# Edge-row loads of layers 1, 2 and 3: issued first in each pipeline trip, with deeper row and edge-feature rings

A Trainium2 kernel in raw Bass, reviewed for correctness before it was run.

## The reference

~~~python
import numpy as np
import jax
import jax.numpy as jnp
def _softmax(x, axis=-1):
    return jax.nn.softmax(x, axis=axis)
def _gelu(x):
    return jax.nn.gelu(x, approximate=True)
def _silu(x):
    return jax.nn.silu(x)
def _sigmoid(x):
    return jax.nn.sigmoid(x)
def _layernorm(x, axis=-1, eps=1e-05):
    m = jnp.mean(x, axis=axis, keepdims=True)
    v = jnp.var(x, axis=axis, keepdims=True)
    return (x - m) / jnp.sqrt(v + eps)
def _scatter_add(tgt, idx, src, axis=0):
    return tgt.at[idx].add(src)
def _segment_sum(src, seg, n):
    return jax.ops.segment_sum(src, seg, n)
kernel_name = 'mk_gnn_resnorm_d4_gnn_r32_29bca6'
def setup_inputs(seed: int=0):
    np.random.seed(seed)
    _w = jnp.asarray
    def _rec_inputs():
        import jax
        import jax.numpy as jnp
        _gk = jax.random.key(seed)
        x = -0.0003713 + 1 * jax.random.normal(jax.random.fold_in(_gk, 1), (3125, 128), jnp.float32)
        src = jax.random.randint(jax.random.fold_in(_gk, 2), (100000,), 0, 3125, jnp.int32)
        dst = jnp.minimum((3125 * jax.random.uniform(jax.random.fold_in(_gk, 3), (100000,)) ** 2.0).astype(jnp.int32), 99999)
        _o = jnp.argsort(dst, stable=True)
        src = src[_o]
        dst = dst[_o]
        edge_attr_32 = 0.000189758 + 1.00013 * jax.random.normal(jax.random.fold_in(_gk, 12), (100000, 32), jnp.float32)
        edge_attr_64 = -5.3897e-05 + 0.999841 * jax.random.normal(jax.random.fold_in(_gk, 13), (100000, 64), jnp.float32)
        edge_weight = -0.000414295 + 0.999828 * jax.random.normal(jax.random.fold_in(_gk, 15), (100000,), jnp.float32)
        return (x, src, dst, edge_attr_32, edge_attr_64, edge_weight)
    x, src, dst, edge_attr_32, edge_attr_64, edge_weight = _rec_inputs()
    def _L0_gnn_setup():
        import jax, jax.numpy as jnp
        import numpy as np
        N = 3125
        E = 12500
        ND = 128
        ED = 64
        HD = 128
        EPS = 1e-05
        def _layernorm(x, g, b):
            m = x.mean(-1, keepdims=True)
            v = ((x - m) ** 2).mean(-1, keepdims=True)
            return (x - m) / jnp.sqrt(v + EPS) * g + b
        key = jax.random.key(seed)
        ks = jax.random.split(key, 16)
        def lin(k, fi, fo):
            s = 1.0 / np.sqrt(fi)
            kw, kb = jax.random.split(k)
            return (jax.random.uniform(kw, (fi, fo), jnp.float32, -s, s), jax.random.uniform(kb, (fo,), jnp.float32, -s, s))
        msg_w1, msg_b1 = lin(ks[3], 2 * ND + ED, HD)
        msg_w2, msg_b2 = lin(ks[4], HD, HD)
        upd_w1, upd_b1 = lin(ks[5], ND + HD, HD)
        upd_w2, upd_b2 = lin(ks[6], HD, ND)
        return {'node_feats': jax.random.normal(ks[0], (N, ND), jnp.float32), 'edge_feats': jax.random.normal(ks[1], (E, ED), jnp.float32), 'edge_index': jax.random.randint(ks[2], (2, E), 0, N, dtype=jnp.int32), 'msg_w1': msg_w1, 'msg_b1': msg_b1, 'ln1_g': jnp.ones((HD,), jnp.float32), 'ln1_b': jnp.zeros((HD,), jnp.float32), 'msg_w2': msg_w2, 'msg_b2': msg_b2, 'upd_w1': upd_w1, 'upd_b1': upd_b1, 'ln2_g': jnp.ones((HD,), jnp.float32), 'ln2_b': jnp.zeros((HD,), jnp.float32), 'upd_w2': upd_w2, 'upd_b2': upd_b2}
    _L0_gnn_all = _L0_gnn_setup()
    _L0_gnn_in = {k: v for k, v in _L0_gnn_all.items() if k in ('msg_w1', 'msg_b1', 'ln1_g', 'ln1_b', 'msg_w2', 'msg_b2', 'upd_w1', 'upd_b1', 'ln2_g', 'ln2_b', 'upd_w2', 'upd_b2')}
    del _L0_gnn_all
    def _L1_gnn_setup():
        import jax, jax.numpy as jnp
        import numpy as np
        N_NODES = 3125
        N_EDGES = 50000
        D_FEAT = 128
        key = jax.random.key(seed)
        k1, k2, k3, k4 = jax.random.split(key, 4)
        feat = jax.random.normal(k1, (N_NODES, D_FEAT), dtype=jnp.float32)
        edge_weight = jax.random.normal(k2, (N_EDGES,), dtype=jnp.float32)
        beta = jnp.ones((1,), dtype=jnp.float32)
        eps = jnp.zeros((1,), dtype=jnp.float32)
        src = jax.random.randint(k3, (N_EDGES,), 0, N_NODES, dtype=jnp.int64)
        dst = jax.random.randint(k4, (N_EDGES,), 0, N_NODES, dtype=jnp.int64)
        return {'feat': feat, 'edge_weight': edge_weight, 'beta': beta, 'eps': eps, 'src': src, 'dst': dst}
    _L1_gnn_all = _L1_gnn_setup()
    _L1_gnn_in = {k: v for k, v in _L1_gnn_all.items() if k in ('beta', 'eps')}
    del _L1_gnn_all
    def _L2_gnn_setup():
        import jax, jax.numpy as jnp
        import numpy as np
        N_NODES = 3125
        N_EDGES = 50000
        IN_DIM = 128
        OUT_DIM = 128
        EDGE_DIM = 32
        EPS = 1e-05
        def _layernorm(h, gamma, beta):
            mu = jnp.mean(h, axis=-1, keepdims=True)
            var = jnp.var(h, axis=-1, keepdims=True)
            return (h - mu) * jax.lax.rsqrt(var + EPS) * gamma + beta
        key = jax.random.key(seed)
        ks = jax.random.split(key, 10)
        hid = OUT_DIM * 2
        x = jax.random.normal(ks[0], (N_NODES, IN_DIM), dtype=jnp.float32)
        edge_index = jax.random.randint(ks[1], (2, N_EDGES), 0, N_NODES, dtype=jnp.int64)
        edge_attr = jax.random.normal(ks[2], (N_EDGES, EDGE_DIM), dtype=jnp.float32)
        W1 = jax.random.normal(ks[3], (IN_DIM + EDGE_DIM, hid), dtype=jnp.float32) / np.sqrt(IN_DIM + EDGE_DIM)
        b1 = jnp.zeros((hid,), jnp.float32)
        g1 = jnp.ones((hid,), jnp.float32)
        be1 = jnp.zeros((hid,), jnp.float32)
        W2 = jax.random.normal(ks[4], (hid, OUT_DIM), dtype=jnp.float32) / np.sqrt(hid)
        b2 = jnp.zeros((OUT_DIM,), jnp.float32)
        Wu = jax.random.normal(ks[5], (IN_DIM + OUT_DIM, OUT_DIM), dtype=jnp.float32) / np.sqrt(IN_DIM + OUT_DIM)
        bu = jnp.zeros((OUT_DIM,), jnp.float32)
        gu = jnp.ones((OUT_DIM,), jnp.float32)
        beu = jnp.zeros((OUT_DIM,), jnp.float32)
        return {'x': x, 'edge_index': edge_index, 'edge_attr': edge_attr, 'W1': W1, 'b1': b1, 'g1': g1, 'be1': be1, 'W2': W2, 'b2': b2, 'Wu': Wu, 'bu': bu, 'gu': gu, 'beu': beu}
    _L2_gnn_all = _L2_gnn_setup()
    _L2_gnn_in = {k: v for k, v in _L2_gnn_all.items() if k in ('W1', 'b1', 'g1', 'be1', 'W2', 'b2', 'Wu', 'bu', 'gu', 'beu')}
    del _L2_gnn_all
    def _L3_gnn_setup():
        import jax, jax.numpy as jnp
        import numpy as np
        N_NODES = 10000
        N_EDGES = 20000
        IN_CH = 128
        OUT_CH = 128
        key = jax.random.key(seed)
        k1, k2, k3, k4 = jax.random.split(key, 4)
        x = jax.random.normal(k1, (N_NODES, IN_CH), dtype=jnp.float32)
        edge_index = jax.random.randint(k2, (2, N_EDGES), 0, N_NODES, dtype=jnp.int64)
        bound = 1.0 / np.sqrt(2 * IN_CH)
        W = jax.random.uniform(k3, (OUT_CH, 2 * IN_CH), dtype=jnp.float32, minval=-bound, maxval=bound)
        b = jax.random.uniform(k4, (OUT_CH,), dtype=jnp.float32, minval=-bound, maxval=bound)
        return {'x': x, 'W': W, 'b': b, 'edge_index': edge_index}
    _L3_gnn_all = _L3_gnn_setup()
    _L3_gnn_in = {k: v for k, v in _L3_gnn_all.items() if k in ('W', 'b')}
    del _L3_gnn_all
    return {'x': x, 'src': src, 'dst': dst, 'edge_attr_32': edge_attr_32, 'edge_attr_64': edge_attr_64, 'edge_weight': edge_weight, 'L0_gnn_msg_w1': _L0_gnn_in['msg_w1'], 'L0_gnn_msg_b1': _L0_gnn_in['msg_b1'], 'L0_gnn_ln1_g': _L0_gnn_in['ln1_g'], 'L0_gnn_ln1_b': _L0_gnn_in['ln1_b'], 'L0_gnn_msg_w2': _L0_gnn_in['msg_w2'], 'L0_gnn_msg_b2': _L0_gnn_in['msg_b2'], 'L0_gnn_upd_w1': _L0_gnn_in['upd_w1'], 'L0_gnn_upd_b1': _L0_gnn_in['upd_b1'], 'L0_gnn_ln2_g': _L0_gnn_in['ln2_g'], 'L0_gnn_ln2_b': _L0_gnn_in['ln2_b'], 'L0_gnn_upd_w2': _L0_gnn_in['upd_w2'], 'L0_gnn_upd_b2': _L0_gnn_in['upd_b2'], 'L1_gnn_beta': _L1_gnn_in['beta'], 'L1_gnn_eps': _L1_gnn_in['eps'], 'L2_gnn_W1': _L2_gnn_in['W1'], 'L2_gnn_b1': _L2_gnn_in['b1'], 'L2_gnn_g1': _L2_gnn_in['g1'], 'L2_gnn_be1': _L2_gnn_in['be1'], 'L2_gnn_W2': _L2_gnn_in['W2'], 'L2_gnn_b2': _L2_gnn_in['b2'], 'L2_gnn_Wu': _L2_gnn_in['Wu'], 'L2_gnn_bu': _L2_gnn_in['bu'], 'L2_gnn_gu': _L2_gnn_in['gu'], 'L2_gnn_beu': _L2_gnn_in['beu'], 'L3_gnn_W': _L3_gnn_in['W'], 'L3_gnn_b': _L3_gnn_in['b']}
def reference(x, src, dst, edge_attr_32, edge_attr_64, edge_weight, L0_gnn_msg_w1, L0_gnn_msg_b1, L0_gnn_ln1_g, L0_gnn_ln1_b, L0_gnn_msg_w2, L0_gnn_msg_b2, L0_gnn_upd_w1, L0_gnn_upd_b1, L0_gnn_ln2_g, L0_gnn_ln2_b, L0_gnn_upd_w2, L0_gnn_upd_b2, L1_gnn_beta, L1_gnn_eps, L2_gnn_W1, L2_gnn_b1, L2_gnn_g1, L2_gnn_be1, L2_gnn_W2, L2_gnn_b2, L2_gnn_Wu, L2_gnn_bu, L2_gnn_gu, L2_gnn_beu, L3_gnn_W, L3_gnn_b):
    import jax
    import jax.numpy as jnp
    def _L0_gnn_ref(node_feats, edge_feats, edge_index, msg_w1, msg_b1, ln1_g, ln1_b, msg_w2, msg_b2, upd_w1, upd_b1, ln2_g, ln2_b, upd_w2, upd_b2):
        import jax, jax.numpy as jnp
        import numpy as np
        N = 3125
        E = 12500
        ND = 128
        ED = 64
        HD = 128
        EPS = 1e-05
        def _layernorm(x, g, b):
            m = x.mean(-1, keepdims=True)
            v = ((x - m) ** 2).mean(-1, keepdims=True)
            return (x - m) / jnp.sqrt(v + EPS) * g + b
        src, tgt = (edge_index[0], edge_index[1])
        src_bi = jnp.concatenate([src, tgt], 0)
        tgt_bi = jnp.concatenate([tgt, src], 0)
        ef_bi = jnp.concatenate([edge_feats, edge_feats], 0)
        mi = jnp.concatenate([node_feats[src_bi], node_feats[tgt_bi], ef_bi], 1)
        h = jax.nn.relu(_layernorm(mi @ msg_w1 + msg_b1, ln1_g, ln1_b)) @ msg_w2 + msg_b2
        agg = jax.ops.segment_sum(h, tgt_bi, num_segments=node_feats.shape[0])
        ui = jnp.concatenate([node_feats, agg], 1)
        upd = jax.nn.relu(_layernorm(ui @ upd_w1 + upd_b1, ln2_g, ln2_b)) @ upd_w2 + upd_b2
        return node_feats + upd
    def _L1_gnn_ref(feat, edge_weight, beta, eps, src, dst):
        import jax, jax.numpy as jnp
        import numpy as np
        N_NODES = 3125
        N_EDGES = 50000
        D_FEAT = 128
        n = feat.shape[0]
        norm = jnp.sqrt(jnp.sum(feat * feat, axis=-1, keepdims=True))
        norm_h = feat / jnp.maximum(norm, 1e-12)
        e = beta[0] * edge_weight
        seg_max = jax.ops.segment_max(e, src, num_segments=n)
        p = jnp.exp(e - seg_max[src])
        seg_sum = jax.ops.segment_sum(p, src, num_segments=n)
        p = p / seg_sum[src]
        msg = norm_h[src] * p[:, None]
        agg = jax.ops.segment_sum(msg, dst, num_segments=n)
        return (1.0 + eps[0]) * feat + agg
    def _L2_gnn_ref(x, edge_index, edge_attr, W1, b1, g1, be1, W2, b2, Wu, bu, gu, beu):
        import jax, jax.numpy as jnp
        import numpy as np
        N_NODES = 3125
        N_EDGES = 50000
        IN_DIM = 128
        OUT_DIM = 128
        EDGE_DIM = 32
        EPS = 1e-05
        def _layernorm(h, gamma, beta):
            mu = jnp.mean(h, axis=-1, keepdims=True)
            var = jnp.var(h, axis=-1, keepdims=True)
            return (h - mu) * jax.lax.rsqrt(var + EPS) * gamma + beta
        row, col = (edge_index[0], edge_index[1])
        msg_in = jnp.concatenate([x[row], edge_attr], axis=-1)
        h = msg_in @ W1 + b1
        h = jax.nn.gelu(_layernorm(h, g1, be1), approximate=False)
        msg = h @ W2 + b2
        agg = jax.ops.segment_sum(msg, col, num_segments=x.shape[0])
        u = jnp.concatenate([x, agg], axis=-1) @ Wu + bu
        u = jax.nn.gelu(_layernorm(u, gu, beu), approximate=False)
        return u + x
    def _L3_gnn_ref(x, W, b, edge_index):
        import jax, jax.numpy as jnp
        import numpy as np
        N_NODES = 10000
        N_EDGES = 20000
        IN_CH = 128
        OUT_CH = 128
        src, dst = (edge_index[0], edge_index[1])
        x_i = x[dst]
        x_j = x[src]
        feat = jnp.concatenate([x_i, x_j - x_i], axis=-1)
        msg = feat @ W.T + b
        out = jax.ops.segment_max(msg, dst, num_segments=x.shape[0])
        return jnp.where(jnp.isfinite(out), out, 0.0)
    edge_index = jnp.stack([src, dst])
    x = _layernorm(x + _L0_gnn_ref(x, edge_attr_64, edge_index, L0_gnn_msg_w1, L0_gnn_msg_b1, L0_gnn_ln1_g, L0_gnn_ln1_b, L0_gnn_msg_w2, L0_gnn_msg_b2, L0_gnn_upd_w1, L0_gnn_upd_b1, L0_gnn_ln2_g, L0_gnn_ln2_b, L0_gnn_upd_w2, L0_gnn_upd_b2), axis=-1)
    x = _layernorm(x + _L1_gnn_ref(x, edge_weight, L1_gnn_beta, L1_gnn_eps, src, dst), axis=-1)
    x = _layernorm(x + _L2_gnn_ref(x, edge_index, edge_attr_32, L2_gnn_W1, L2_gnn_b1, L2_gnn_g1, L2_gnn_be1, L2_gnn_W2, L2_gnn_b2, L2_gnn_Wu, L2_gnn_bu, L2_gnn_gu, L2_gnn_beu), axis=-1)
    x = _layernorm(x + _L3_gnn_ref(x, L3_gnn_W, L3_gnn_b, edge_index), axis=-1)
    return x
_drawn_inputs = setup_inputs
def setup_inputs(seed=0):
    import zlib
    import numpy as np
    out = dict(_drawn_inputs(seed))
    spreads = {'L0_gnn_ln1_g': (1.0, 0.2),
     'L0_gnn_ln1_b': (0.0, 0.411),
     'L0_gnn_ln2_g': (1.0, 0.2),
     'L0_gnn_ln2_b': (0.0, 0.363),
     'L2_gnn_b1': (0.0, 0.1),
     'L2_gnn_g1': (1.0, 0.2),
     'L2_gnn_be1': (0.0, 0.1),
     'L2_gnn_b2': (0.0, 0.1),
     'L2_gnn_bu': (0.0, 0.8),
     'L2_gnn_gu': (1.0, 0.2),
     'L2_gnn_beu': (0.0, 0.1)}
    factors = {'edge_attr_64': 3.768,
     'edge_weight': 6.197,
     'L0_gnn_msg_b1': 4.205,
     'L0_gnn_upd_b1': 55.77}
    for name, (base, spread) in spreads.items():
        noise = np.random.default_rng([zlib.crc32(name.encode()), seed]).standard_normal(out[name].shape)
        drawn = base * np.exp(spread * noise) if base else spread * noise
        out[name] = jnp.asarray(drawn.astype(out[name].dtype))
    for name, factor in factors.items():
        out[name] = (out[name] * factor).astype(out[name].dtype)
    return out
~~~

## The kernel before

This version passed the check below.

Parts that the change does not touch are left out, as marked.

~~~python
import concourse.bass as bass
from concourse import mybir
from contextlib import ExitStack
P = 128
N = 3125
NBLK = 25
NPAD = NBLK * P
DUMMY = NPAD - 1
E = 100000
NCH = 784
EP = NCH * P
CB = 4
NBAT = NCH // CB
NG = NBAT // 2
GE = 2 * CB * P
TR = NPAD + P
KT = 4
XW = 132
SUB = 28
NSAMP = NCH * P // SUB
BIG = 3.0e38
MASK = 2.0 ** 120
MAGIC = float(0x5f3759df)
EPS = 1e-5
# ... lines 25 to 27 left out
ALU = mybir.AluOpType
ACT = mybir.ActivationFunctionType
AX = mybir.AxisListType.X
class Queues:
# ... lines 32 to 38 left out
    def sem(self, name):
        s = self.ctx.enter_context(self.nc.semaphore(name))
# ... lines 41 to 55 left out
    def op(self, eng, fn, *after):
# ... lines 57 to 61 left out
        return (name, self.count[name])
    def dma(self, eng, name, fn, *after):
        self.wait(eng, after)
        self.count[name] += 16
# ... lines 66 to 112 left out
def build(nc, A, out):
    with ExitStack() as ctx:
        Q = Queues(nc, ctx)
        op, dma = Q.op, Q.dma
        def sb(name, shape, dt=F32):
            return ctx.enter_context(nc.sbuf_tensor(name, [P] + shape, dt))
        def dram(name, shape, dt=F32):
            return nc.dram_tensor(name, shape, dt).ap()
        AW = 40400
        arena = Arena(sb("arena", [AW]), AW)
        PS = ctx.enter_context(nc.psum_tensor("PS", [P, 4096], F32))
        def bank(i, n=512):
            return PS[:, 512 * i:512 * i + n]
        ident = sb("ident", [P])
# ... lines 127 to 189 left out
        def step(eng, fn):
            state["last"] = op(eng, fn, state["last"])
            return state["last"]
        def load(fns, eng="sp", sem=s_ld):
            for fn in fns:
                tok = dma(eng, sem, fn, state["last"])
# ... lines 196 to 217 left out
        PN = PS[:, 0:NPAD].rearrange("p (b f) -> p b f", f=P)
# ... lines 219 to 298 left out
        def gather(sems, b, T, idx, dst, *after):
# ... lines 300 to 304 left out
            return tok
        def pipeline(stages):
            last = max(lag for lag, _ in stages)
            for i in range(NBAT + last):
# ... lines 309 to 323 left out
        def grow(v, g):
            return row(v[g * GE:(g + 1) * GE], GE)
        def backend(b, nh, psT, psB, s, Ob, H, rowsR, after_T, op0, op1, init, srcs=None):
            g, h0 = b // 2, (b % 2) * CB * P
            kr = rowsR[g % len(rowsR)][:, h0:h0 + CB * P]
# ... lines 329 to 333 left out
            put("scan", b, op("dve", scan, after_T, g0("kR", g), g0("scan", b - 1), g0("B", b - 2)))
        def backend2(b, nh, psB, s, Ob, H):
            def B(e):
                for c in range(CB):
# ... lines 338 to 344 left out
            put("so", b, dma("sp", o_sem[b % 3], lambda e: e.dma_start(
                H[b * CB * P:(b + 1) * CB * P, :].rearrange("(c p) f -> p c f", p=P), Ob[b % 3]), g0("O", b)))
        def rows_load(b, rowsR, R, n=4):
            if b % 2 == 0:
                g = b // 2
# ... lines 350 to 354 left out
        def sort_by_destination(dI, dFt, sFt, wI, dPf):
            L = Queues(nc, ctx, "f_")
# ... lines 357 to 361 left out
            KW = EP // 8
# ... lines 363 to 396 left out
            J = 14
            FW = 99
            R = [arena.get(J, FW) for _ in range(2)]
            O = [arena.get(J * P) for _ in range(2)]
# ... lines 401 to 449 left out
        def edge_lists():
# ... lines 451 to 475 left out
            step("dve", lambda e: e.tensor_reduce(small[:, 0, 0:1], kt, AX, ALU.add))
            step("pe", lambda e: e.matmul(PS[:, 0:1], onesF[:, :], small[:, 0, 0:1], start=True, stop=True))
            step("dve", lambda e: e.tensor_copy(flag[:, 1:2], PS[:, 0:1]))
            mark = arena.at
# ... lines 480 to 500 left out
            for k in range(KT):
                dma("sp", s_init, lambda e, k=k: e.dma_start(
                    tabs[k].rearrange("(p r) c -> p (r c)", p=P), zero[:, 0:TR // P * XW]), state["last"])
            load([
                lambda e: e.dma_start(dF.rearrange("(p j) -> p j", j=NCH), dFt),
                lambda e: e.dma_start(sF.rearrange("(p j) -> p j", j=NCH), sFt),
                lambda e: e.dma_start(wF.rearrange("(p j) -> p j", j=NCH), wI),
                lambda e: e.dma_start(keepR.rearrange("(p j) -> p j", j=NCH), kb),
                lambda e: e.dma_start(negR.rearrange("(p j) -> p j", j=NCH), nb),
                lambda e: e.dma_start(sampR.rearrange("(p j) -> p j", j=SUB), samp),
            ])
            dma("sp", s_init, lambda e: e.dma_start(T0b[NPAD:TR, :], zero[:, 0:2 * P]), state["last"])
            load([lambda e, i=i, t=t: e.dma_start(rows[0:112, i, :, :], t.rearrange("(t q p) -> q t p", q=112, p=P))
                  for i, t in enumerate((sF, dF, wF))] +
# ... lines 515 to 551 left out
            with nc.allow_non_contiguous_dma(reason="3200 counts, once"):
                load([lambda e: e.dma_start(ubR[0:1].rearrange("(a b) -> a b", a=1), onep[0:1, 0:1]),
                      lambda e: e.dma_start(ubR[1:NPAD + 1].rearrange("(b p) -> p b", p=P), small[:, 4, :],
                                            allow_slow_non_contiguous=True)])
                load([lambda e: e.dma_start(small[:, 5, :], ubR[0:NPAD].rearrange("(b p) -> p b", p=P),
                                            allow_slow_non_contiguous=True)])
            step("dve", lambda e: e.tensor_tensor(deg[:, :], small[:, 4, :], small[:, 5, :], ALU.subtract))
            step("dve", lambda e: e.tensor_scalar(has[:, :], deg[:, :], 0.5, None, ALU.is_gt))
# ... lines 560 to 568 left out
            step("dve", digits2)
            step("pe", lambda e: e.matmul(PS[:, 0:NG], onesF[0:1, :], dstF[0:1, 0:NCH:8], start=True, stop=True))
            step("dve", lambda e: e.tensor_copy(d0B, PS[:, 0:NG]))
            step("dve", lambda e: e.tensor_scalar(small[:, 12, 0:1], pcol[:, :], -float(NPAD), None, ALU.add))
# ... lines 573 to 584 left out
            step("dve", lambda e: e.tensor_scalar(idxG[:, :], rel.rearrange("p g c -> p (g c)"), float(DUMMY), None,
                                                  ALU.add))
            step("pe", lambda e: e.matmul(PS[:, 0:1], onesF[:, :], small[:, 13, 0:1], start=True, stop=True))
            step("dve", lambda e: e.tensor_copy(flag[:, 0:1], PS[:, 0:1]))
        def L0_tables():
# ... lines 590 to 613 left out
        def L0_edges():
            Q.barrier()
            arena.reset()
            NR = 7
            Gs = [arena.get(CB, 2 * P) for _ in range(NR)]
            eT = [arena.get(GE) for _ in range(3)]
            sR = [arena.get(GE) for _ in range(3)]
            wR = [arena.get(GE) for _ in range(3)]
            dR = [arena.get(GE) for _ in range(3)]
            kR = [arena.get(GE, dt=BF16) for _ in range(4)]
            Tw = [arena.get(2 * P) for _ in range(4)]
            OT = [arena.get(CB * P) for _ in range(2)]
            r1 = [arena.get(CB * P) for _ in range(2)]
            r2 = [arena.get(CB, P) for _ in range(2)]
            s1 = [arena.get(CB * P) for _ in range(2)]
            Ob = [arena.get(CB, P) for _ in range(2)]
            R2 = [arena.get(CB, P) for _ in range(2)]
            Sm = [arena.get(CB, P) for _ in range(6)]
# ... lines 632 to 646 left out
            OL = arena.get(C2, P)
            OH = arena.get(C2, NBLK)
            fst = arena.get(C2)
            RH = arena.get(C2, 2, NBLK)
            DM = [arena.get(C2 + 1, NBLK) for _ in range(2)]
            DS = [arena.get(C2 + 1, NBLK) for _ in range(2)]
            DX = arena.get(C2 + 1, NBLK)
            op("dve", lambda e: e.memset(DM[0][:, C2, :], -BIG))
            op("dve", lambda e: e.memset(DS[0][:, C2, :], 0.0))
            for x2 in X2:
                op("dve", lambda e, x2=x2: e.memset(x2[:, :, P:XW], 0.0))
            for t in eT:
                op("dve", lambda e, t=t: e.memset(t[64:65, :], 1.0))
            Q.barrier()
# ... lines 661 to 664 left out
            def L0_rows(b):
                if b % 2 == 0:
                    g = b // 2
                    put("eT", g, Q.dma_either("sp", e_sem[g % 3], *edge_features(0, 64, eT[g % 3][0:64, :], g * GE),
                                              g0("C", b - 5)))
                    put("sR", g, dma("sp", s_sem[g % 3], lambda e: e.dma_start(sR[g % 3], grow(sF, g)), g0("S1", b - 5)))
                    put("wR", g, dma("sp", w_sem[g % 3], lambda e: e.dma_start(wR[g % 3], grow(wF, g)), g0("S", b - 5)))
                    put("dR", g, dma("sp", d_sem[g % 3], lambda e: e.dma_start(dR[g % 3], grow(dF, g)), g0("OT", b - 5)))
                    put("kR", g, dma("sp", k_sem[g % 4], lambda e: e.dma_start(kR[g % 4], grow(keepR, g)),
                                     g0("scan", b - 7)))
                    def window(e):
                        v = e.value_load(d0I[0:1, g:g + 1], min_val=0, max_val=NPAD - 1)
                        return e.dma_start(Tw[g % 4], T0b[bass.ds(v, P), :])
                    put("Tw", g, dma("sp", t_sem[g % 4], window, g0("C", b - 7)))
            def L0_gather(b):
                put("gs", b, gather(gs_sem[0:NR], b, T0, srcI, Gs[b % NR], g0("T", b - NR)))
# ... lines 681 to 701 left out
            def L0_C(b):
                g, h0 = b // 2, b % 2 * CB * P
                def C(e):
                    for c in range(CB):
                        e.matmul(psC[:, c * 2 * P:(c + 1) * 2 * P], eT[g % 3][0:65, h0 + c * P:h0 + (c + 1) * P],
                                 We[0:65, :], start=True, stop=False)
                        ins = e.matmul(psC[:, c * 2 * P:(c + 1) * 2 * P], OT[b % 2][:, c * P:(c + 1) * P],
                                       Tw[g % 4], start=False, stop=True)
                    return ins
                put("C", b, op("pe", C, g0("eT", g), g0("OT", b), g0("Tw", g), g0("t", b - 1)))
            def L0_t(b):
                t = Gs[b % NR]
# ... lines 714 to 809 left out
            def L0_Z(b):
                if b % 2 == 0:
                    return
                def Z(e):
                    for c in range(C2):
                        ins = e.matmul(bank(7)[:, c * 50:(c + 1) * 50], OL[:, c, :],
                                       RH[:, c, :, :].rearrange("p a b -> p (a b)"), start=True, stop=True)
                    return ins
                put("Z", b, op("pe", Z, g0("RH", b), g0("mul", b - 2)))
            zz = bank(7, 50 * C2).rearrange("p (c t n) -> p c t n", t=2, n=NBLK)
            def L0_dm(b):
                if b % 2 == 0:
# ... lines 822 to 850 left out
            def L0_T(b):
                t = Gs[b % NR]
                def T(e):
                    for c in range(CB):
                        for hh in range(2):
                            ins = e.transpose(bank(2 + hh)[:, c * P:(c + 1) * P], t[:, c, hh * P:(hh + 1) * P],
                                              ident[:, :])
                    return ins
                put("T", b, op("pe", T, g0("D", b), g0("r", b - 1)))
            def L0_r(b):
                def r(e):
                    e.activation(r1[b % 2], bank(2), ACT.Relu, bias=cols[:, 1:2], scale=cols[:, 0:1])
                    return e.activation(flat(r2[b % 2]), bank(3), ACT.Relu, bias=cols[:, 1:2], scale=cols[:, 0:1])
                put("r", b, op("act", r, g0("T", b), g0("scan", b - 2), g0("B", b - 2)))
            def L0_scan(b):
                g, h0 = b // 2, b % 2 * CB * P
                put("scan", b, op("dve", lambda e: e.tensor_tensor_scan(
                    s1[b % 2], kR[g % 4][:, h0:h0 + CB * P], r1[b % 2],
                    s1[(b - 1) % 2][:, CB * P - 1:CB * P] if b else 0.0, ALU.mult, ALU.add),
                    g0("r", b), g0("kR", g), g0("scan", b - 1), g0("B", b - 2)))
            def L0_B(b):
                def B(e):
                    for c in range(CB):
                        e.transpose(bank(4)[:, c * P:(c + 1) * P], s1[b % 2][:, c * P:(c + 1) * P], ident[:, :])
                    for c in range(CB):
                        ins = e.transpose(bank(5)[:, c * P:(c + 1) * P], r2[b % 2][:, c, :], ident[:, :])
                    return ins
                put("B", b, op("pe", B, g0("scan", b), g0("r", b), g0("O", b - 1), g0("R2", b - 1)))
            def L0_OR(b):
                put("R2", b, op("act", lambda e: e.activation(flat(R2[b % 2]), bank(5), ACT.Copy),
                                g0("B", b), g0("SS", b - 2)))
                put("O", b, op("act", lambda e: e.activation(flat(Ob[b % 2]), bank(4), ACT.Copy),
                               g0("B", b), g0("so", b - 2)))
                put("so", b, dma("sp", o_sem[b % 2], lambda e: e.dma_start(
                    H0[b * CB * P:(b + 1) * CB * P, :].rearrange("(c p) f -> p c f", p=P), Ob[b % 2]), g0("O", b)))
            def L0_SS(b):
                def SS(e):
                    for c in range(CB):
                        ins = e.matmul(bank(6)[:, c * P:(c + 1) * P], Sm[b % 6][:, c, :], R2[b % 2][:, c, :],
                                       start=True, stop=True)
                    return ins
                put("SS", b, op("pe", SS, g0("R2", b), g0("S1", b), g0("X", b - 1)))
            def L0_X(b):
                def X(e):
                    e.activation(X2[b % 3][:, :, P], cn[b % 8], ACT.Copy, bias=float(P), scale=1.0 / MASK)
                    return e.activation(X2[b % 3][:, :, 0:P], bank(6).rearrange("p (c f) -> p c f", f=P), ACT.Copy)
                put("X", b, op("act", X, g0("SS", b), g0("sc", b - 3)))
            def L0_scatter(b):
                toks = []
                for c in range(CB):
                    k = CB * b + c
                    prev = tk.get(("tab", k - KT))
                    tok = dma("pool", tab_sem[k % KT], lambda e, c=c, k=k: e.indirect_dma_start(
                        out=tabs[k % KT], out_offset=bass.IndirectOffsetOnAxis(ap=iA[b % 10][:, c:c + 1], axis=0),
                        in_=X2[b % 3][:, c, :], in_offset=None, compute_op=ALU.add), g0("X", b), g0("S4", b), prev)
                    put("tab", k, tok)
                    toks.append(tok)
                put("sc", b, toks)
            pipeline([(0, L0_rows), (9, L0_scatter), (8, L0_X), (3, L0_t), (8, L0_mul), (3, L0_V), (6, L0_T), (7, L0_B), (2, L0_C),
                      (2, L0_S1), (4, L0_ex), (6, L0_r), (7, L0_dm), (3, L0_S2), (7, L0_OR), (4, L0_rs), (6, L0_Z),
                      (5, L0_D), (5, L0_A), (3, L0_S4), (7, L0_SS), (3, L0_sq), (7, L0_DX), (1, L0_OT),
# ... lines 912 to 915 left out
        def L0_nodes():
# ... lines 917 to 920 left out
            F = arena.get(NBLK, P)
            Y = arena.get(NBLK, P)
            Z = arena.get(NBLK, P)
# ... lines 924 to 940 left out
            for k in range(KT):
                lt = dma("sp", tbs[k % 2], lambda e, k=k: e.dma_start(
                    tb[k % 2], tabs[k][0:NPAD, :].rearrange("(b p) d -> p b d", p=P)), adds.get(k - 2))
                def acc(e, k=k):
# ... lines 945 to 963 left out
        def L1_table():
            Q.barrier()
            arena.reset()
            Z = arena.get(NBLK, P)
            tX = arena.get(NBLK, XW)
            step("dve", lambda e: e.tensor_tensor(Z, xn[:, :, :], xn[:, :, :], ALU.mult))
            step("dve", lambda e: e.tensor_reduce(small[:, 0, :], Z, AX, ALU.add))
            step("dve", lambda e: e.tensor_scalar(small[:, 1, :], small[:, 0, :], 1e-35, None, ALU.max))
            state["last"] = rsqrt(small[:, 1, :], small[:, 2, :], small[:, 14, :], small[:, 15, :], state["last"])
            step("dve", lambda e: e.tensor_tensor(small[:, 2, :], small[:, 2, :], small[:, 0, :], ALU.mult))
            step("dve", lambda e: e.tensor_scalar(small[:, 2, :], small[:, 2, :], 1e-12, None, ALU.max))
            step("dve", lambda e: e.tensor_scalar(small[:, 3, :], Sx[:, :], 0.5, None, ALU.is_lt))
            step("dve", lambda e: e.tensor_tensor(small[:, 3, :], small[:, 3, :], Sx[:, :], ALU.add))
            step("dve", lambda e: e.tensor_tensor(small[:, 2, :], small[:, 2, :], small[:, 3, :], ALU.mult))
            step("dve", lambda e: e.reciprocal(small[:, 4, :], small[:, 2, :]))
            step("dve", lambda e: e.tensor_tensor(tX[:, :, 0:P], xn[:, :, :], bf(small[:, 4, :]), ALU.mult))
            step("dve", lambda e: e.memset(tX[:, :, P + 1:XW], 0.0))
            step("dve", lambda e: e.tensor_copy(tX[:, :, P], Mx[:, :]))
            load([lambda e: e.dma_start(T1.rearrange("(b p) d -> p b d", p=P), tX)])
        def L1_edges():
            Q.barrier()
            arena.reset()
            tk.clear()
            G = [arena.get(CB, XW) for _ in range(6)]
            kR = [arena.get(GE, dt=BF16) for _ in range(4)]
            s1 = [arena.get(1, CB * P) for _ in range(2)]
            Ob = [arena.get(CB, P) for _ in range(3)]
            pm = [arena.get(CB) for _ in range(4)]
            pp = [arena.get(CB) for _ in range(4)]
            eq, er = [arena.get(256) for _ in range(2)], [arena.get(256) for _ in range(2)]
            e3 = [arena.get(3, 256, dt=BF16) for _ in range(2)]
            raw = [t.rearrange("f (q c) -> (f q) c", q=4) for t in (eTs[64:96, :], A["ea32T"])]
            cut = S32.rearrange("(k f) (q c) -> (f q) k c", f=32, q=4)
            q_sem = ring("sS", 2)
            def cut_load(b):
                if b % 2 == 0:
                    g = b // 2
                    sl = slice(256 * g, 256 * g + 256)
                    put("eq", g, Q.dma_either("sp", e_sem[g % 2], lambda: unsorted["sp"] > 0,
                                              lambda e: e.dma_start(eq[g % 2], raw[0][:, sl]),
                                              lambda e: e.dma_start(eq[g % 2], raw[1][:, sl]),
                                              g0("r1", g - 2), g0("c1", g - 2)))
            def cut_1(b):
                if b % 2 == 0:
                    g = b // 2
                    put("c1", g, op("act", lambda e: e.activation(e3[g % 2][:, 0, :], eq[g % 2], ACT.Copy),
# ... lines 1010 to 1012 left out
                    g = b // 2
                    put("r1", g, op("dve", lambda e: e.tensor_tensor(er[g % 2], eq[g % 2], e3[g % 2][:, 0, :],
                                                                     ALU.subtract), g0("c1", g), g0("c3", g - 2)))
            def cut_2(b):
                if b % 2 == 0:
                    g = b // 2
                    put("c2", g, op("act", lambda e: e.activation(e3[g % 2][:, 1, :], er[g % 2], ACT.Copy),
                                    g0("r1", g)))
            def cut_3(b):
                if b % 2 == 0:
                    g = b // 2
                    put("c3", g, op("dve", lambda e: e.tensor_tensor(e3[g % 2][:, 2, :], er[g % 2], e3[g % 2][:, 1, :],
                                                                     ALU.subtract), g0("c2", g)))
            def cut_store(b):
                if b % 2 == 0:
                    g = b // 2
                    sl = slice(256 * g, 256 * g + 256)
                    dma("sp", q_sem[g % 2], lambda e: e.dma_start(cut[:, 0:3, sl], e3[g % 2]), g0("c3", g))
                    put("sS", g, dma("sp", q_sem[g % 2], lambda e: e.dma_start(cut[:, 3, sl], e3[g % 2][:, 0, :]),
                                     g0("c3", g)))
            def L1_load(b):
                rows_load(b, kR, keepR)
                put("gs", b, gather(gsem[0:6], b, T1, srcI, G[b % 6], g0("T", b - 6)))
            def L1_front(b):
                put("pm", b, op("dve", lambda e: e.tensor_tensor(pm[b % 4], eF[:, CB * b:CB * b + CB],
                                                                 G[b % 6][:, :, P], ALU.subtract),
                                g0("gs", b), g0("p", b - 4)))
                put("p", b, op("act", lambda e: e.activation(pp[b % 4], pm[b % 4], ACT.Exp), g0("pm", b), g0("D", b - 4)))
                G_ = G[b % 6][:, :, 0:P]
                put("D", b, op("dve", lambda e: e.tensor_tensor(G_, G_, bf(pp[b % 4]), ALU.mult), g0("p", b)))
                def T(e):
                    for c in range(CB):
                        ins = e.transpose(bank(b % 3)[:, c * P:(c + 1) * P], G[b % 6][:, c, 0:P], ident[:, :])
                    return ins
                put("T", b, op("pe", T, g0("D", b), g0("gs", b), g0("scan", b - 3)))
            pipeline([(4, lambda b: backend2(b, 1, bank(3), s1, Ob, H1)),
                      (3, lambda b: backend(b, 1, [bank(b % 3)], None, s1, Ob, H1, kR, g0("T", b), ALU.mult, ALU.add, 0.0)),
                      (2, L1_front), (6, cut_store), (2, cut_1), (3, cut_r), (4, cut_2), (5, cut_3),
                      (0, cut_load), (0, L1_load)])
        def L1_nodes_L2_table():
            Q.barrier()
            arena.reset()
            state["last"] = None
            tk.clear()
            F = arena.get(NBLK, P)
            Y = arena.get(NBLK, P)
            Z = arena.get(NBLK, P)
            xT = arena.get(NBLK, P)
            big = arena.get(NBLK, 2 * P)
            gather_ends(H1, P, F)
            step("dve", lambda e: e.tensor_tensor(F, F, bf(has[:, :]), ALU.mult))
            step("dve", lambda e: e.tensor_scalar(small[:, 0, 0:1], epsc[:, :], 2.0, None, ALU.add))
            step("dve", lambda e: e.scalar_tensor_tensor(out=Y, in0=xn[:, :, :], scalar=small[:, 0, 0:1], in1=F,
                                                         op0=ALU.mult, op1=ALU.add))
            ln_plain(Y, Z)
            W1 = A["L2_gnn_W1"]
            load([lambda e: e.dma_start(W1ab[:, :], W1[0:P, :]),
                  lambda e: e.dma_start(wD[:, :], row(A["L2_gnn_b1"], 2 * P))] +
                 [lambda e, k=k: e.dma_start(wC[32 * k:32 * k + 32, :], W1[P:P + 32, :]) for k in range(4)] +
                 [lambda e, i=i, n=n: e.dma_start(cols[:, 2 * i:2 * i + 2], A[n].rearrange("(h n) -> n h", n=P),
                                                  allow_slow_non_contiguous=True)
                  for i, n in enumerate(("L2_gnn_g1", "L2_gnn_be1"))])
            center(W1ab[:, :], 2 * P, P, 0)
            center(wC[:, :], 2 * P, P, 1)
            center(wD[:, :], 2 * P, P, 2)
            cut = [arena.get(2 * P, dt=BF16) for _ in range(3)]
            step("dve", lambda e: e.tensor_copy(cut[0], wC[:, :]))
            step("dve", lambda e: e.tensor_tensor(wC[:, :], wC[:, :], cut[0], ALU.subtract))
            step("dve", lambda e: e.tensor_copy(cut[1], wC[:, :]))
            step("dve", lambda e: e.tensor_tensor(cut[2], wC[:, :], cut[1], ALU.subtract))
            def stacks(e):
                e.tensor_copy(wX[0:96, :], cut[0][0:96, :])
                e.tensor_copy(wX[96:128, :], cut[1][96:128, :])
                e.tensor_copy(wY[0:32, :], cut[2][0:32, :])
                e.tensor_copy(wY[32:64, :], cut[1][32:64, :])
                return e.tensor_copy(wY[64:96, :], cut[1][64:96, :])
            step("dve", stacks)
            transposed(xn, xT)
            table(xT, W1ab[:, :], 2 * P, T2, big, wD[:, :])
        def L2_edges():
            Q.barrier()
            arena.reset()
            tk.clear()
            G = [arena.get(CB, 2 * P) for _ in range(10)]
            kR = [arena.get(GE, dt=BF16) for _ in range(6)]
            eT = [arena.get(GE, dt=BF16) for _ in range(2)]
            hT = [arena.get(2, CB * P) for _ in range(2)]
            s2 = [arena.get(2, CB * P) for _ in range(2)]
            Ob = [arena.get(CB, 2 * P) for _ in range(3)]
            ja = arena.get(CB, 2 * P, dt=BF16)
            C4 = 4 * CB
            var = [arena.get(C4) for _ in range(3)]
            rst = [arena.get(C4) for _ in range(3)]
            nh_, na_ = arena.get(C4), arena.get(C4)
            def L2_load(b):
                rows_load(b, kR, keepR, 6)
                if b % 2 == 0:
                    g = b // 2
                    put("eT", g, dma("sp", e_sem[g % 2], lambda e: e.dma_start(eT[g % 2], S32[:, g * GE:(g + 1) * GE]),
                                     g0("C", b - 3)))
                put("gs", b, gather(gsem, b, T2, srcI, G[b % 10], g0("T", b - 10)))
            psC = PS[:, 0:1024]
            def L2_front(b):
                g, h0 = b // 2, (b % 2) * CB * P
                def C(e):
                    for c in range(CB):
                        o, r = psC[:, c * 2 * P:(c + 1) * 2 * P], slice(h0 + c * P, h0 + (c + 1) * P)
                        e.matmul(o, eT[g % 2][:, r], wX[:, :], start=True, stop=False)
                        ins = e.matmul(o, eT[g % 2][0:96, r], wY[0:96, :], start=False, stop=True)
                    return ins
                put("C", b, op("pe", C, g0("eT", g), g0("t", b - 1)))
            def L2_t(b):
                t = G[b % 10]
                put("t", b, op("dve", lambda e: e.tensor_tensor(flat(t), flat(t), psC, ALU.add), g0("gs", b), g0("C", b)))
            def L2_sq(b):
                q, o, t = b // 4, b % 4 * CB, G[b % 10]
                def sq(e):
                    for c in range(CB):
                        ins = e.activation(ja[:, c, :], t[:, c, :], ACT.Square, accum_out=var[q % 3][:, o + c:o + c + 1])
                    return ins
                put("sq", b, op("act", sq, g0("t", b), g0("rs", 4 * q - 9), g0("sq", b - 1)))
            def L2_rstd(b):
                if b % 4 != 3:
                    return
                v, r = var[b // 4 % 3], rst[b // 4 % 3]
                tok = op("dve", lambda e: e.tensor_scalar(v, v, 1.0 / (2 * P), EPS, ALU.mult, ALU.add), g0("sq", b))
                tok = rsqrt(v, r, nh_, na_, tok, g0("T", b - 12))
                for k in range(4):
                    put("rs", b - k, tok)
            def L2_D(b):
                t, r = G[b % 10], rst[b // 4 % 3][:, b % 4 * CB:b % 4 * CB + CB]
                put("D", b, op("dve", lambda e: e.tensor_tensor(t, t, bf(r, 2 * P), ALU.mult),
                               g0("rs", b), g0("sq", b)))
            def L2_T(b):
                t = G[b % 10]
                def T(e):
                    for h in range(2):
                        for c in range(CB):
                            ins = e.transpose(bank(2 + h)[:, c * P:(c + 1) * P], t[:, c, h * P:(h + 1) * P],
                                              ident[:, :])
                    return ins
                put("T", b, op("pe", T, g0("D", b), g0("sq", b), g0("r", b - 1)))
            def L2_r(b):
                def r(e):
                    for h in range(2):
                        ins = e.activation(hT[b % 2][:, h, :], bank(2 + h), ACT.Gelu, bias=cols[:, 2 + h:3 + h],
                                           scale=cols[:, h:h + 1])
                    return ins
                put("r", b, op("act", r, g0("T", b), g0("scan", b - 2)))
            def L2_scan(b):
                backend(b, 2, None, None, s2, Ob, H2, kR, g0("r", b), ALU.mult, ALU.add, 0.0,
                        srcs=[hT[b % 2][:, 0, :], hT[b % 2][:, 1, :]])
            def L2_back(b):
                backend2(b, 2, PS[:, 2048:3072], s2, Ob, H2)
            pipeline([(3, L2_t), (9, L2_T), (2, L2_front), (9, L2_r), (11, L2_back), (3, L2_sq), (10, L2_scan),
                      (4, L2_rstd), (8, L2_D), (0, L2_load)])
        def L2_nodes_L3_table():
            Q.barrier()
            arena.reset()
            state["last"] = None
            tk.clear()
            F = arena.get(NBLK, 2 * P)
            Y = arena.get(NBLK, P)
            Z = arena.get(NBLK, P)
            xT = arena.get(NBLK, P)
            aT = arena.get(NBLK, P)
            bT = arena.get(NBLK, P)
            load([lambda e: e.dma_start(wA[:, 0:P], A["L2_gnn_W2"][0:P, :]),
                  lambda e: e.dma_start(wA[:, P:2 * P], A["L2_gnn_W2"][P:2 * P, :]),
                  lambda e: e.dma_start(wB[:, 0:P], A["L2_gnn_Wu"][0:P, :]),
                  lambda e: e.dma_start(wB[:, P:2 * P], A["L2_gnn_Wu"][P:2 * P, :]),
                  lambda e: e.dma_start(wC[:, 0:P], A["WaT"][:, :]),
                  lambda e: e.dma_start(wD[:, 0:P], A["WbT"][:, :])] +
                 [lambda e, i=i, n=n: e.dma_start(v_[:, i, 0:P], row(A[n], P)) for i, n in enumerate(
                     ("L2_gnn_b2", "L2_gnn_bu", "L2_gnn_gu", "L2_gnn_beu", "L3_gnn_b"))])
            center(wB[:, 0:P], P, P, 0)
# ... lines 1189 to 1195 left out
            product([(aT, wA[:, 0:P]), (bT, wA[:, P:2 * P])])
            step("dve", lambda e: e.tensor_tensor(Y, bc(v_[:, 0, 0:P]), bf(deg[:, :]), ALU.mult))
            step("dve", lambda e: e.tensor_tensor(Y, Y, PN, ALU.add))
            transposed(Y, aT)
            transposed(xn, xT)
            product([(xT, wB[:, 0:P]), (aT, wB[:, P:2 * P])])
            step("dve", lambda e: e.tensor_tensor(Y, PN, bc(v_[:, 1, 0:P]), ALU.add))
            ln_affine(Y, Z, v_[:, 2, 0:P], v_[:, 3, 0:P])
            step("act", lambda e: e.activation(Y, Y, ACT.Gelu))
            step("dve", lambda e: e.scalar_tensor_tensor(out=Y, in0=xn[:, :, :], scalar=2.0, in1=Y,
                                                         op0=ALU.mult, op1=ALU.add))
            ln_plain(Y, Z)
            transposed(xn, xT)
            product([(xT, wD[:, 0:P])])
            step("act", lambda e: e.activation(Y, PN, ACT.Copy))
            load([lambda e: e.dma_start(T3.rearrange("(b p) d -> p b d", p=P), Y)])
        def L3_edges():
            Q.barrier()
            arena.reset()
            tk.clear()
            G = [arena.get(CB, P) for _ in range(6)]
            kR = [arena.get(GE, dt=BF16) for _ in range(4)]
            s1 = [arena.get(1, CB * P) for _ in range(2)]
            Ob = [arena.get(CB, P) for _ in range(3)]
            def L3_load(b):
                rows_load(b, kR, negR)
                put("gs", b, gather(gsem[0:6], b, T3, srcI, G[b % 6], g0("T", b - 6)))
            def L3_front(b):
                def T(e):
                    for c in range(CB):
                        ins = e.transpose(bank(b % 3)[:, c * P:(c + 1) * P], G[b % 6][:, c, :], ident[:, :])
                    return ins
                put("T", b, op("pe", T, g0("gs", b), g0("scan", b - 3)))
            pipeline([(4, lambda b: backend2(b, 1, bank(3), s1, Ob, H3)),
                      (3, lambda b: backend(b, 1, [bank(b % 3)], None, s1, Ob, H3, kR, g0("T", b), ALU.add, ALU.max, -BIG)),
                      (2, L3_front), (0, L3_load)])
        def L3_nodes():
            Q.barrier()
            arena.reset()
            state["last"] = None
            tk.clear()
            F = arena.get(NBLK, P)
            Y = arena.get(NBLK, P)
            Z = arena.get(NBLK, P)
            xT = arena.get(NBLK, P)
            gather_ends(H3, P, F)
            transposed(xn, xT)
            product([(xT, wC[:, 0:P])])
            step("dve", lambda e: e.tensor_tensor(Y, PN, bc(v_[:, 4, 0:P]), ALU.add))
            step("dve", lambda e: e.tensor_tensor(Y, Y, F, ALU.add))
            step("dve", lambda e: e.tensor_tensor(Y, Y, bf(has[:, :]), ALU.mult))
            step("dve", lambda e: e.tensor_tensor(Y, Y, xn[:, :, :], ALU.add))
            ln_plain(Y, Z)
            nf = N // P
            load([lambda e: e.dma_start(out[0:nf * P, :].rearrange("(b p) d -> p b d", p=P), xn[:, 0:nf, :]),
# ... lines 1251 to 1265 left out
        def _(e):
            for f in Q.q["sp"]:
                f(e)
        @block.tensor
# ... lines 1270 to 1284 left out
def kernel(**inputs):
# ... lines 1286 to 1298 left out
    W = a.pop("L3_gnn_W")
    arrays = {"x": x, "src": src, "dst": dst, "edge_weight": ew, "ea32": e32, "ea64": e64, "ea32T": np.ascontiguousarray(e32.T), "ea64T": np.ascontiguousarray(e64.T),
              "WaT": np.ascontiguousarray(W[:, 0:P].T), "WbT": np.ascontiguousarray(W[:, P:2 * P].T)}
    arrays.update(a)
    nc = bacc.Bacc("TRN2", target_bir_lowering=False, num_devices=1)
    feed, A = {}, {}
    for name, v in arrays.items():
        feed[f"in_{name}"] = np.ascontiguousarray(v)
        A[name] = nc.dram_tensor(f"in_{name}", v.shape, mybir.dt.from_np(v.dtype), kind="ExternalInput").ap()
    out = nc.dram_tensor("out_x", (N, P), F32, kind="ExternalOutput").ap()
# ... lines 1309 to 1312 left out
~~~

## The change

The edge phases of the last three layers stream per-edge rows (keep or mask rows, and edge features) through small SBUF rings filled by the SP queue. The change makes these loads the first stage of every pipeline trip, so that they no longer queue behind the trip's result stores. The mask-row ring of layers 1 and 3 grows from four to six slots, and layer 2's edge-feature ring from two to three, with waits and semaphore indices adjusted to match. The arithmetic is meant to stay the same.

~~~diff
--- before.py
+++ after.py
@@ -984,9 +984,9 @@
             Q.barrier()
             arena.reset()
             tk.clear()
             G = [arena.get(CB, XW) for _ in range(6)]
-            kR = [arena.get(GE, dt=BF16) for _ in range(4)]
+            kR = [arena.get(GE, dt=BF16) for _ in range(6)]
             s1 = [arena.get(1, CB * P) for _ in range(2)]
             Ob = [arena.get(CB, P) for _ in range(3)]
             pm = [arena.get(CB) for _ in range(4)]
             pp = [arena.get(CB) for _ in range(4)]
@@ -1030,9 +1030,8 @@
                     dma("sp", q_sem[g % 2], lambda e: e.dma_start(cut[:, 0:3, sl], e3[g % 2]), g0("c3", g))
                     put("sS", g, dma("sp", q_sem[g % 2], lambda e: e.dma_start(cut[:, 3, sl], e3[g % 2][:, 0, :]),
                                      g0("c3", g)))
             def L1_load(b):
-                rows_load(b, kR, keepR)
                 put("gs", b, gather(gsem[0:6], b, T1, srcI, G[b % 6], g0("T", b - 6)))
             def L1_front(b):
                 put("pm", b, op("dve", lambda e: e.tensor_tensor(pm[b % 4], eF[:, CB * b:CB * b + CB],
                                                                  G[b % 6][:, :, P], ALU.subtract),
@@ -1044,12 +1043,13 @@
                     for c in range(CB):
                         ins = e.transpose(bank(b % 3)[:, c * P:(c + 1) * P], G[b % 6][:, c, 0:P], ident[:, :])
                     return ins
                 put("T", b, op("pe", T, g0("D", b), g0("gs", b), g0("scan", b - 3)))
-            pipeline([(4, lambda b: backend2(b, 1, bank(3), s1, Ob, H1)),
+            pipeline([(0, lambda b: rows_load(b, kR, keepR, 6)), (0, cut_load),
+                      (4, lambda b: backend2(b, 1, bank(3), s1, Ob, H1)),
                       (3, lambda b: backend(b, 1, [bank(b % 3)], None, s1, Ob, H1, kR, g0("T", b), ALU.mult, ALU.add, 0.0)),
                       (2, L1_front), (6, cut_store), (2, cut_1), (3, cut_r), (4, cut_2), (5, cut_3),
-                      (0, cut_load), (0, L1_load)])
+                      (0, L1_load)])
         def L1_nodes_L2_table():
             Q.barrier()
             arena.reset()
             state["last"] = None
@@ -1094,32 +1094,33 @@
             arena.reset()
             tk.clear()
             G = [arena.get(CB, 2 * P) for _ in range(10)]
             kR = [arena.get(GE, dt=BF16) for _ in range(6)]
-            eT = [arena.get(GE, dt=BF16) for _ in range(2)]
+            eT = [arena.get(GE, dt=BF16) for _ in range(3)]
             hT = [arena.get(2, CB * P) for _ in range(2)]
             s2 = [arena.get(2, CB * P) for _ in range(2)]
             Ob = [arena.get(CB, 2 * P) for _ in range(3)]
             ja = arena.get(CB, 2 * P, dt=BF16)
             C4 = 4 * CB
             var = [arena.get(C4) for _ in range(3)]
             rst = [arena.get(C4) for _ in range(3)]
             nh_, na_ = arena.get(C4), arena.get(C4)
-            def L2_load(b):
+            def L2_rows(b):
                 rows_load(b, kR, keepR, 6)
                 if b % 2 == 0:
                     g = b // 2
-                    put("eT", g, dma("sp", e_sem[g % 2], lambda e: e.dma_start(eT[g % 2], S32[:, g * GE:(g + 1) * GE]),
-                                     g0("C", b - 3)))
+                    put("eT", g, dma("sp", e_sem[g % 3], lambda e: e.dma_start(eT[g % 3], S32[:, g * GE:(g + 1) * GE]),
+                                     g0("C", b - 5)))
+            def L2_load(b):
                 put("gs", b, gather(gsem, b, T2, srcI, G[b % 10], g0("T", b - 10)))
             psC = PS[:, 0:1024]
             def L2_front(b):
                 g, h0 = b // 2, (b % 2) * CB * P
                 def C(e):
                     for c in range(CB):
                         o, r = psC[:, c * 2 * P:(c + 1) * 2 * P], slice(h0 + c * P, h0 + (c + 1) * P)
-                        e.matmul(o, eT[g % 2][:, r], wX[:, :], start=True, stop=False)
-                        ins = e.matmul(o, eT[g % 2][0:96, r], wY[0:96, :], start=False, stop=True)
+                        e.matmul(o, eT[g % 3][:, r], wX[:, :], start=True, stop=False)
+                        ins = e.matmul(o, eT[g % 3][0:96, r], wY[0:96, :], start=False, stop=True)
                     return ins
                 put("C", b, op("pe", C, g0("eT", g), g0("t", b - 1)))
             def L2_t(b):
                 t = G[b % 10]
@@ -1163,9 +1164,9 @@
                 backend(b, 2, None, None, s2, Ob, H2, kR, g0("r", b), ALU.mult, ALU.add, 0.0,
                         srcs=[hT[b % 2][:, 0, :], hT[b % 2][:, 1, :]])
             def L2_back(b):
                 backend2(b, 2, PS[:, 2048:3072], s2, Ob, H2)
-            pipeline([(3, L2_t), (9, L2_T), (2, L2_front), (9, L2_r), (11, L2_back), (3, L2_sq), (10, L2_scan),
+            pipeline([(0, L2_rows), (3, L2_t), (9, L2_T), (2, L2_front), (9, L2_r), (11, L2_back), (3, L2_sq), (10, L2_scan),
                       (4, L2_rstd), (8, L2_D), (0, L2_load)])
         def L2_nodes_L3_table():
             Q.barrier()
             arena.reset()
@@ -1213,21 +1214,21 @@
             Q.barrier()
             arena.reset()
             tk.clear()
             G = [arena.get(CB, P) for _ in range(6)]
-            kR = [arena.get(GE, dt=BF16) for _ in range(4)]
+            kR = [arena.get(GE, dt=BF16) for _ in range(6)]
             s1 = [arena.get(1, CB * P) for _ in range(2)]
             Ob = [arena.get(CB, P) for _ in range(3)]
             def L3_load(b):
-                rows_load(b, kR, negR)
                 put("gs", b, gather(gsem[0:6], b, T3, srcI, G[b % 6], g0("T", b - 6)))
             def L3_front(b):
                 def T(e):
                     for c in range(CB):
                         ins = e.transpose(bank(b % 3)[:, c * P:(c + 1) * P], G[b % 6][:, c, :], ident[:, :])
                     return ins
                 put("T", b, op("pe", T, g0("gs", b), g0("scan", b - 3)))
-            pipeline([(4, lambda b: backend2(b, 1, bank(3), s1, Ob, H3)),
+            pipeline([(0, lambda b: rows_load(b, kR, negR, 6)),
+                      (4, lambda b: backend2(b, 1, bank(3), s1, Ob, H3)),
                       (3, lambda b: backend(b, 1, [bank(b % 3)], None, s1, Ob, H3, kR, g0("T", b), ALU.add, ALU.max, -BIG)),
                       (2, L3_front), (0, L3_load)])
         def L3_nodes():
             Q.barrier()
~~~

## The check

The check is the build for the chip, then a run in the instruction-level simulator with its race detector on. The run must end, and the outputs must be finite and agree with the reference within bounds. The ways it can end:

A. it passes
B. a data race: two accesses to the same memory (SBUF, PSUM or DRAM) that nothing orders, a PSUM bank conflict among them
C. a semaphore race: a wait that different increments can meet, or an increment or clear that is not ordered with a wait and can change what the wait sees
D. deadlock or hang: instructions wait on each other for ever, whether the build finds the cycle, the simulator stops, or the run times out
E. NaN or inf turns up in an output or on the way
F. wrong values: finite, but they differ from the reference by more than the check allows
G. a read of memory that was never written or still holds another tile's data, or an access out of bounds
H. the build refuses the kernel: no space, an operand or instruction that the hardware rules do not allow, or a check of the builder such as low-precision accumulation
I. the chip stops the program with an error

## The review, before the run

**Order of emission.** Waits come from `g0(...)` tokens. If a token is looked up before its producer is emitted, the wait is presumably lost, so moving a stage to the front is the main risk. Each moved wait was checked at trip i = b.

- **`rows_load(b, kR, keepR, 6)` and its `negR` twin.** The body is elided. Layer 2 already ran it with n = 6, and layer 0 writes the four-slot form as `g0("scan", b - 7)`, so the general form should be `b - 2n + 1`, here b-11. Slot g%6 last served group g-6, batches b-12 and b-11, so scan(b-11) is the last reader.
  - Layers 1 and 3 scan at lag 3, so scan(b-11) was emitted at trip b-8.
  - Layer 2 scans at lag 10, so it was emitted at trip b-1. This is one trip of margin, and enough for the front position. A wait on b-10 would have been lost by this move.
- **Layer 2 `eT`.** Slot g%3 last held group g-3, batches b-6 and b-5. The wait is `g0("C", b - 5)`. C has lag 2, so the token was emitted at trip b-3. PE runs in order, so C(b-5) covers C(b-6). Both matmuls in `C` now read `eT[g % 3]`, so no reader keeps the old modulus.
- **`cut_load`.** Group g is loaded at trip 2g. r1(g-2) was emitted at trip 2g-1 and c1(g-2) at trip 2g-2. The ring stays at two and both readers of `eq` are waited for. Previously the same trip's `cut_store` wait on c3(g-3) came first on SP and covered r1(g-2). The load now relies on its own tokens, and it carries them.

**Readers of `kR`.** `backend` picks `rowsR[g % len(rowsR)]`, so six tiles give g%6, matching n = 6. The scan waits on `g0("kR", g)`, emitted at least three or ten trips earlier.

**Semaphores.** Load g+3 on `e_sem[g % 3]` waits for a C that itself waited for load g, so two loads are never in flight on one semaphore. The six-slot row loads follow the same argument through scan. Layer 0 uses `e_sem[g % 3]`, and layer 2 already used six row slots. The rings should therefore be long enough, unless layer 0's elided lines bind a local `e_sem`. Counts are kept per name, and `Q.barrier()` separates phases.

**Deadlock.** Every wait names a token already emitted, and engine queues follow emission order, so no cycle can form. SP may stall earlier in a trip on r1 or scan, but those do not need any later SP entry.

**DRAM.** `S32` is finished in layer 1 and read in layer 2 across `Q.barrier()`. In trip 0 only lag-0 stages run, so the first `eT` load is no closer to that barrier than before. `keepR` and `negR` are only read in these phases.

**Space.** Each extra bf16 row tile of 1024 elements is 512 fp32 words. Layer 2 needs roughly 10240 + 3072 + 1536 + 2048 + 2048 + 3072 + 512 words plus small tiles, about 22.7k of `AW = 40400`. Layers 1 and 3 are smaller.

**`cut_store` and `e3`.** `cut_store` still precedes `cut_1`, so sS(g-2), emitted in trip 2g+2, exists before c1(g) in that same trip.

**PSUM, shapes, numerics.** Banks, matmul flags, scan operands and dtypes are untouched. PSUM waits on `scan`, `t` and `r` keep their relative order. Removing `rows_load` from `L1_load` and `L3_load` leaves the gather with its own wait `g0("T", b - 6)`.

**Least trusted place.** The elided body of `rows_load`, together with layer 2's one-trip margin on scan(b-11). After that comes the scope and length of `e_sem`. The old layer 2 and layer 0 code support both.

A 0.87, B 0.05, C 0.02, D 0.01, E 0.005, F 0.01, G 0.005, H 0.025, I 0.005

Forecast: A

## The result

The version passed the check.

## Which parts matter

Each of these was run through the same check:

- the change without its part at lines 988 to 988 (from `kR = [arena.get(GE, dt=BF16) for _ in range(4)]`) of the kernel before: was refused by the build ("IndexError: list index out of range /   line 1266, in build: @block.sync /   line 1269, in _: f(e)")
- the change without its part at lines 1034 to 1051 (from `rows_load(b, kR, keepR)`) of the kernel before: produced NaN or inf ("NonfiniteError: arena has 114 nan elements, 0.1739501953125%")

## Why

**Three lines must agree on the ring length.** For layers 1 and 3 they are the tile count in `kR = [... for _ in range(6)]`, the last argument of `rows_load(b, kR, keepR, 6)` or its `negR` twin, and the reader in `backend`, which takes `rowsR[g % len(rowsR)]`. The reader follows the list and the loader follows its argument. The two part runs break this agreement in layer 1 from opposite sides.

With four tiles kept and the loader told six, the build stopped with "IndexError: list index out of range", inside `f(e)` under `@block.sync`. The reader cannot go past the end of the list, so the failing index is the loader's. Counting groups, g = 4 (trip 8) is the first that asks for index 4 of a four-tile list.

With six tiles and the old `rows_load(b, kR, keepR)`, whose default is `n=4`, the run met "arena has 114 nan elements, 0.1739501953125%". That percentage means an operand of 65,536 elements, which is 128 partitions by `CB * P` = 512, the size of one scan's mask operand. The loader filled slots 0 to 3, while the reader's g = 4 and g = 5 went to slots 4 and 5, which no load of this phase filled.

The small NaN share suggests leftover fp32 bytes read as bf16. Random low halves alone would give about 127 NaNs. This reading is an inference; the message does not name the slot or the writer.

**Reuse of a row slot.** Slot g%6 last served group g-6, whose final scan is batch b-11. The printed four-slot form in layer 0, `g0("scan", b - 7)`, suggests the six-slot wait is on b-11, although the body of `rows_load` is left out. Scan has lag 3 in layers 1 and 3, so that token is eight trips old. In layer 2 scan has lag 10, so it was issued at trip b-1, one trip before the front stage asks. With scan at lag 11, the token would come later in the same trip than its wait; not run.

**Layer 2 `eT`.** Slot g%3 was last read by batches b-6 and b-5. The load waits on `g0("C", b - 5)`, issued at trip b-3, and PE takes its work in order. Both matmuls in `C` use `eT[g % 3]`. Two slots with the new b-5 wait would let a load overwrite the slot while C(b-4) or C(b-3) may still read it. One matmul left at `g % 2` would read the wrong slot whenever g % 2 and g % 3 differ, which is four groups in every six. Neither was run.

**`cut_load` at the front.** Its slot g%2 is freed by r1(g-2) and c1(g-2). These were issued at trips 2g-1 and 2g-2, and the load at trip 2g names both. It no longer comes behind the same trip's `cut_store` on SP, but it does not need that order.

**Semaphores and space.** The next load on `e_sem[g % 3]` waits for a C that itself waited for the previous load on it, so two loads are never in flight on one. Layer 2's buffers, small tiles included, take about 22.7k of the 40,400 words.

**Not settled.** Both part runs concern ring length in layer 1; the second also puts the row loads and `cut_load` back at the end of the trip, where the passing version before had them. No run isolates the front position, the layer 2 part or the layer 3 part. For these there is the passing run of the whole and the count of trips above.

## On a chip

The pass shows ordering and values in the simulator; nothing shown measures whether issuing the loads first saves time on a chip. The Trainium skill's "DMA: Bandwidth & Descriptors" says that only the full completion count tells that data has landed, and the printed scan and `C` wait on the tokens of their loads, whose count `Queues.dma` raises by 16; the bodies of `rows_load`, `gather` and `Queues.wait` and the waits of `cut_1` are left out. No chip run is shown.

## The review in hindsight

The forecast was right. The step that decided it was under **Readers of `kR`**: "so six tiles give g%6, matching n = 6". Both part runs fail when that agreement is broken, one at the loader's index and one at the reader's slot. The trip counts for scan(b-11) and C(b-5), and the tracing of `cut_load` back to its own two tokens, closed the other suspicions.

One limit remains. The wait `b - 2n + 1` was inferred from layer 0 and from the old layer 2 call. The part runs confirm that the loader indexes by its argument, but do not show the wait itself. The review also did not say what a mismatch of tile count and argument would do, which proved to be the informative failure here.

## What to carry to other kernels

When a ring changes length, list every place that turns a group number into a slot: the allocation, the loader's argument or its default, and the reader's modulus. A loader longer than the list stopped the build here; a loader shorter than the reader's modulus built cleanly and gave NaN in the run. When a load moves to the front of a pipeline trip, count from the stage lags the trip in which each awaited token is issued. The Trainium skill's "DMA: Bandwidth & Descriptors" also asks for one semaphore per in-flight slot, so count semaphores along with slots.
